# A change to a kernel

A Trainium2 kernel in raw Bass. Each change is traced through the code before it is run; then its result is given, and at the end why.

## The inputs

From the reference program:

~~~python
kernel_name = 'mk_gnn_ffn_d2_gnn_r32_bdd3d2'
~~~

The reference program's inputs, by name, type and shape:

~~~text
x: float32 [256, 512]
src: int32 [8192]
dst: int32 [8192]
L0_gnn_weight: float32 [512, 512]
L0_gnn_bias: float32 [512]
L0_ffn_g_w: float32 [64, 512]
L0_ffn_gate_bias: float32 [64]
L0_ffn_w1: float32 [66, 512, 64]
L0_ffn_w2: float32 [66, 64, 512]
L0_ffn_w3: float32 [66, 512, 64]
L1_gnn_W_l: float32 [512, 512]
L1_gnn_W_r: float32 [512, 512]
L1_gnn_b: float32 [512]
L1_ffn_ln_scale: float32 [512]
L1_ffn_ln_bias: float32 [512]
L1_ffn_shared_in_w: float32 [2048, 512]
L1_ffn_shared_out_w: float32 [512, 1024]
L1_ffn_shared_out_b: float32 [512]
L1_ffn_expert_in_w: float32 [2048, 512]
L1_ffn_expert_out_weight: float32 [8, 512, 1024]
L1_ffn_expert_out_bias: float32 [8, 512]
L1_ffn_group_gate_w: float32 [2, 512]
L1_ffn_expert_gate_w: float32 [8, 512]
L1_ffn_group_bias: float32 [2]
L1_ffn_expert_bias: float32 [8]
~~~

## The kernel

This version passes the check below. Parts that the changes do not touch are left out, as marked.

~~~python
from contextlib import ExitStack
import concourse.bass as bass
from concourse import mybir
F32 = mybir.dt.float32
F32R = mybir.dt.float32r
BF16 = mybir.dt.bfloat16
I32 = mybir.dt.int32
U32 = mybir.dt.uint32
ALU = mybir.AluOpType
ACT = mybir.ActivationFunctionType
AX = mybir.AxisListType
P = 128
TOKENS, FEATURES, EDGES = 256, 512, 8192
TILES = TOKENS // P
CHUNKS = FEATURES // P
EDGE_COLS = EDGES // P
LN_EPS = 1e-5
EXPERTS, TOP_K, PAIRS, ROUTED_PAIRS = 64, 6, 33, 32
UNITS, HIDDEN_CHUNKS, EXPERTS1, GROUPS = 16, 8, 8, 2
GATES1 = EXPERTS1 + GROUPS
SLOTS = 4
SLAB_W = 2048
PAIR_W = 1536
UNIT_W = 1024
GCN_SLAB = 0
PAIR_SLAB = 1
SAGE_R_SLAB = PAIR_SLAB + PAIRS
SAGE_L_SLAB = SAGE_R_SLAB + 1
IN_SLAB = SAGE_L_SLAB + 1
IN_SLABS = UNITS // 2
OUT_SLAB = IN_SLAB + IN_SLABS
OUT_SLABS = 2 + 2 * EXPERTS1
SLABS = OUT_SLAB + OUT_SLABS
HOT_COLS, HOT_BUFS = 4, 4
HOT_GROUPS = EDGE_COLS // HOT_COLS
ACT_GROUPS = 2
DVE_GROUPS = HOT_GROUPS - ACT_GROUPS
LOOP_FIRST, LOOP_ROUNDS = 3, 6
LOOP_END = LOOP_FIRST + LOOP_ROUNDS * SLOTS
BIG = 1e30
def slab_width(s):
    return PAIR_W if PAIR_SLAB <= s < SAGE_R_SLAB else SLAB_W
def used_value(s):
    return s + 1 if s < IN_SLAB else s + 1 - IN_SLABS
def build(nc, x_in, src_in, dst_in, gcn_w_in, gcn_b_in, pairs_in, gates_in, gate_bias_in,
          sage_r_in, sage_l_in, sage_b_in, ln_scale_in, ln_bias_in, units_in, outs_in, out_bias_in,
          gate1_bias_in, out):
    with ExitStack() as ctx:
        def sb(name, shape, dt=F32):
            return ctx.enter_context(nc.sbuf_tensor(name, shape, dt))
        def sem(name):
            return ctx.enter_context(nc.semaphore(name))
# ... lines 53 to 55 left out
        gates = sb("gates", [P, CHUNKS, P])
        gates_hi = sb("gates_hi", [P, CHUNKS, P], F32R)
# ... lines 58 to 65 left out
        iota_i = sb("iota_i", [P, TOKENS], I32)
        iota_b = sb("iota_b", [P, TOKENS, HOT_COLS], BF16)
# ... lines 68 to 72 left out
        ident_r = sb("ident_r", [P, P], F32R)
        edges_i = sb("edges_i", [P, 2, EDGE_COLS], I32)
        edges_b = sb("edges_b", [P, 2, EDGE_COLS], BF16)
        edges_f = sb("edges_f", [P, 2, ACT_GROUPS * HOT_COLS])
        hot_slots = range(2, SLOTS)
        hot = [raw[slot][:].bitcast(BF16).rearrange("p (b e n j) -> p b e n j", e=2, n=TOKENS, j=HOT_COLS)[:, b]
               for slot in hot_slots for b in range(HOT_BUFS // len(hot_slots))]
        count_t = sb("count_t", [P, TILES, TOKENS])
        both_ways = sb("both_ways", [P, TILES, TOKENS])
# ... lines 82 to 88 left out
        resid = sb("resid", [P, TILES, FEATURES])
        hot_act = [sb("hot_act", [P, 2, TOKENS, HOT_COLS], BF16),
                   resid[:].rearrange("p t f -> p (t f)").bitcast(BF16).rearrange("p (e n j) -> p e n j", e=2, j=HOT_COLS)]
        z = sb("z", [P, TILES, FEATURES])
        zT_hi = sb("zT_hi", [P, CHUNKS, TOKENS], F32R)
# ... lines 94 to 135 left out
        bank = [ctx.enter_context(nc.psum_tensor(f"bank{i}", [P, 512], F32)) for i in range(8)]
        y = bank[0:2]
        gate_ps = bank[2:4]
        up_ps = bank[4:6]
        misc = bank[6:8]
        pair_banks = [(gate_ps[0], up_ps[0]), (gate_ps[1], up_ps[1]), (y[0], y[1]), (misc[0], misc[1])]
        edges_in, x_in_s, consts_in = sem("edges_in"), sem("x_in"), sem("consts_in")
        raw_in = [sem(f"raw_in{i}") for i in range(SLOTS)]
        hi_done, gcn_lo_done, lo_done = sem("hi_done"), sem("gcn_lo_done"), sem("lo_done")
        slab_used = sem("slab_used")
        gates_hi_done, gates_lo_done = sem("gates_hi_done"), sem("gates_lo_done")
        pool_const, pool_chain, pad_done = sem("pool_const"), sem("pool_chain"), sem("pad_done")
        selectors_done = sem("selectors_done")
        x1_hi_done, x1_lo_done, x2_copied = sem("x1_hi_done"), sem("x1_lo_done"), sem("x2_copied")
        bias_added = sem("bias_added")
        var_ready, rstd_ready, z_ready = sem("var_ready"), sem("rstd_ready"), sem("z_ready")
        transposed, zT_hi_done, zT_lo_done = sem("transposed"), sem("zT_hi_done"), sem("zT_lo_done")
        affine_in, scaled = sem("affine_in"), sem("scaled")
        hot_ready, hot_used = sem("hot_ready"), sem("hot_used")
        edges_f_ready, distance_done, act_hot_ready = sem("edges_f_ready"), sem("distance_done"), sem("act_hot_ready")
        count_copied, count_flipped = sem("count_copied"), sem("count_flipped")
        deg_ready, dinv_ready = sem("deg_ready"), sem("dinv_ready")
        u_hi_done, u_lo_done = sem("u_hi_done"), sem("u_lo_done")
        u_ps_ready, gcn_ready = sem("u_ps_ready"), sem("gcn_ready")
        logitsT_ready, logitsT_copied = sem("logitsT_ready"), sem("logitsT_copied")
        logits_ready, max_ready, exp_ready = sem("logits_ready"), sem("max_ready"), sem("exp_ready")
        comb_ready, comb_hi_done, comb_lo_done = sem("comb_ready"), sem("comb_hi_done"), sem("comb_lo_done")
        combT_ps, combT_ready, rows_in = sem("combT_ps"), sem("combT_ready"), sem("rows_in")
        up_ready, silu_done, glu_done = sem("up_ready"), sem("silu_done"), sem("glu_done")
        spread, g_done, g_hi_done, g_lo_done = sem("spread"), sem("g_done"), sem("g_hi_done"), sem("g_lo_done")
        agg_ready = sem("agg_ready")
        sage_ready = sem("sage_ready")
        logits1_ready = sem("logits1_ready")
        exp1_in, exp1_done = sem("exp1_in"), sem("exp1_done")
        count1_ready, count1T_ps, count1T_ready = sem("count1_ready"), sem("count1T_ps"), sem("count1T_ready")
        shared_ready, expert_ready, added = sem("shared_ready"), sem("expert_ready"), sem("added")
        dve_chain = sem("dve_chain")
        result_ready, stored = sem("result_ready"), sem("stored")
        block = ctx.enter_context(nc.Block())
        def g_parts(p):
            return 2 if p == PAIRS - 1 else p % 2
        def tile_of(a, t):
            return a[:, :, t * P:(t + 1) * P]
        def low_wait(eng, s):
            eng.wait_ge(lo_done, s)
        @block.sync
        def _(sp):
            def load(slot, source, width):
                sp.dma_start(raw[slot][:, 0:width], source).then_inc(raw_in[slot], 16)
            sp.dma_start(edges_i[:, 0, :], src_in.rearrange("(p j) -> p j", p=P)).then_inc(edges_in, 16)
            sp.dma_start(edges_i[:, 1, :], dst_in.rearrange("(p j) -> p j", p=P)).then_inc(edges_in, 16)
            sp.dma_start(x[:], x_in.rearrange("(t p) f -> p t f", p=P)).then_inc(x_in_s, 16)
            load(0, gcn_w_in, SLAB_W)
            for s in range(PAIR_SLAB, 2 * SLOTS):
                if s == hot_slots[0]:
                    sp.wait_ge(hot_used, HOT_GROUPS)
                elif s == SLOTS:
                    sp.wait_ge(gcn_lo_done, 1)
                elif s > SLOTS:
                    low_wait(sp, s - SLOTS)
                load(s % SLOTS, pairs_in[s - PAIR_SLAB], PAIR_W)
            with sp.Fori(0, 6) as i:
                for j in range(SLOTS):
                    s = 2 * SLOTS + SLOTS * i + j
                    low_wait(sp, s - SLOTS)
                    load(j, pairs_in[bass.ds(s - PAIR_SLAB, 1), :, :].rearrange("a p w -> p (a w)"), PAIR_W)
            sp.wait_ge(deg_ready, TILES)
            sp.dma_start(ln_scale, ln_scale_in.partition_broadcast(P)).then_inc(affine_in, 16)
            sp.dma_start(ln_bias, ln_bias_in.partition_broadcast(P)).then_inc(affine_in, 16)
            for s in range(8 * SLOTS, 12 * SLOTS):
                low_wait(sp, s - SLOTS)
                if s < SAGE_R_SLAB:
                    load(s % SLOTS, pairs_in[s - PAIR_SLAB], PAIR_W)
                elif s == SAGE_R_SLAB:
                    load(s % SLOTS, sage_r_in, SLAB_W)
                elif s == SAGE_L_SLAB:
                    load(s % SLOTS, sage_l_in, SLAB_W)
                elif s < OUT_SLAB:
                    load(s % SLOTS, units_in[s - IN_SLAB], SLAB_W)
                else:
                    load(s % SLOTS, outs_in[s - OUT_SLAB], SLAB_W)
            with sp.Fori(0, 3) as i:
                for j in range(SLOTS):
                    s = 12 * SLOTS + SLOTS * i + j
                    low_wait(sp, s - SLOTS)
                    load(j, outs_in[bass.ds(s - OUT_SLAB, 1), :, :].rearrange("a p w -> p (a w)"), SLAB_W)
            for s in range(15 * SLOTS, SLABS):
                low_wait(sp, s - SLOTS)
                load(s % SLOTS, outs_in[s - OUT_SLAB], SLAB_W)
            for t in range(TILES):
                sp.wait_ge(result_ready, t + 1)
                sp.dma_start(out[t * P:(t + 1) * P, :], resid[:, t, :]).then_inc(stored, 16)
            sp.wait_ge(stored, 16 * TILES)
        @block.gpsimd
        def _(pool):
            chain = [0]
            def link(ins):
                chain[0] += 1
                ins.then_inc(pool_chain, 1)
                pool.wait_ge(pool_chain, chain[0])
            link(nc.gpsimd.iota(iota_i[:], [[1, TOKENS]], base=0, channel_multiplier=0))
            nc.gpsimd.tensor_copy(iota_b[:], iota_i[:].unsqueeze(2).to_broadcast([P, TOKENS, HOT_COLS])).then_inc(pool_const, 1)
            link(nc.gpsimd.memset(ident[:], 0.0))
            nc.gpsimd.affine_select(out=ident[:], in_=ident[:], compare_op=ALU.not_equal, fill=1.0, base=0,
                                    pattern=[[-1, P]], channel_multiplier=1).then_inc(pool_const, 1)
            link(nc.gpsimd.memset(minus_half[:], -0.5))
            nc.gpsimd.memset(gates[:], 0.0).then_inc(pad_done, 1)
            def inverse_roots(n):
                for t in range(TILES):
                    pool.wait_ge(var_ready, TILES * (n - 1) + t + 1)
                    nc.gpsimd.tensor_tensor(rstd[:, t:t + 1], var_eps[:, t:t + 1], minus_half[:, t:t + 1],
                                            ALU.pow).then_inc(rstd_ready, 1)
            inverse_roots(1)
            pool.wait_ge(hi_done, GCN_SLAB + 1)
            nc.gpsimd.tensor_tensor(w_lo[0][:], raw[0][:], w_hi[0][:].bitcast(F32), ALU.subtract).then_inc(gcn_lo_done, 1)
            nc.gpsimd.tensor_copy(iota_f[:], iota_i[:, 0:EXPERTS]).then_inc(pool_const, 1)
            link(nc.gpsimd.memset(diag[:], 0.0))
            nc.gpsimd.affine_select(out=diag[:], in_=diag[:], compare_op=ALU.not_equal, fill=1.0, base=0,
                                    pattern=[[P, TILES], [-1, TOKENS]], channel_multiplier=1).then_inc(pool_const, 1)
            link(nc.gpsimd.memset(pair_sel_f[:], 1.0))
            link(nc.gpsimd.affine_select(out=pair_sel_f[:, 0:64], in_=pair_sel_f[:, 0:64], compare_op=ALU.is_ge,
                                         fill=0.0, base=1, pattern=[[0, 64]], channel_multiplier=-1))
            link(nc.gpsimd.affine_select(out=pair_sel_f[:, 64:P], in_=pair_sel_f[:, 64:P], compare_op=ALU.is_ge,
                                         fill=0.0, base=-2, pattern=[[0, 64]], channel_multiplier=1))
            nc.gpsimd.tensor_copy(pair_sel[:], pair_sel_f[:]).then_inc(selectors_done, 1)
            nc.gpsimd.tensor_copy(ident_r[:], ident[:]).then_inc(selectors_done, 1)
            nc.gpsimd.memset(count1[:], 1.0).then_inc(pool_const, 1)
            pool.wait_ge(gates_hi_done, 1)
            nc.gpsimd.tensor_tensor(gates_lo[:], gates[:], gates_hi[:].bitcast(F32), ALU.subtract).then_inc(gates_lo_done, 1)
            pool.wait_ge(x_in_s, 16)
            pool.wait_ge(consts_in, 16 * 6)
            pool.wait_ge(hot_used, HOT_GROUPS)
            for t in range(TILES):
                nc.gpsimd.tensor_tensor(resid[:, t, :], x[:, t, :], gcn_b[:], ALU.add).then_inc(bias_added, 1)
            pool.wait_ge(deg_ready, TILES)
            nc.gpsimd.tensor_tensor(dinv[:], deg[:], minus_half[:], ALU.pow).then_inc(dinv_ready, 1)
            inverse_roots(2)
            inverse_roots(3)
            for t in range(TILES):
                pool.wait_ge(x2_copied, t + 1)
                nc.gpsimd.tensor_tensor(x[:, t, :], resid[:, t, :], sage_b[:], ALU.add).then_inc(bias_added, 1)
            inverse_roots(4)
        @block.scalar
        def _(act):
            act.dma_start(gcn_b[:], gcn_b_in.partition_broadcast(P)).then_inc(consts_in, 16)
            act.wait_ge(pad_done, 1)
            act.dma_start(gates[:, :, 0:EXPERTS + GATES1], gates_in).then_inc(consts_in, 16)
            nc.scalar.activation(table_load[:], minus_half[:], ACT.Copy)
            act.dma_start(gate_bias[:], gate_bias_in.partition_broadcast(P)).then_inc(consts_in, 16)
            act.dma_start(sage_b[:], sage_b_in.partition_broadcast(P)).then_inc(consts_in, 16)
            act.dma_start(gate1_bias[:], gate1_bias_in.partition_broadcast(P)).then_inc(consts_in, 16)
            act.dma_start(out_bias[:], out_bias_in).then_inc(consts_in, 16)
            def high(s, slot, width, used=None):
                act.wait_ge(raw_in[slot], (s - slot) * (16 // SLOTS) + 16)
                if used is not None:
                    act.wait_ge(slab_used, used)
                nc.scalar.activation(w_hi[slot][:, 0:width], raw[slot][:, 0:width], ACT.Copy).then_inc(hi_done, 1)
            def split_tile(n, t):
                act.wait_ge(transposed, TILES * n + t + 1)
                nc.scalar.activation(tile_of(zT_hi, t), misc[t][:].rearrange("p (c n) -> p c n", c=CHUNKS),
                                     ACT.Copy).then_inc(zT_hi_done, 1)
            def split_transposed(n):
                for t in range(TILES):
                    split_tile(n, t)
            def copy_logits(n):
                act.wait_ge(logitsT_ready, n)
                nc.scalar.activation(logitsT[:], misc[0][:, 0:TOKENS], ACT.Copy).then_inc(logitsT_copied, 1)
            high(0, 0, SLAB_W)
            split_transposed(0)
            act.wait_ge(consts_in, 16 * 6)
            nc.scalar.activation(gates_hi[:], gates[:], ACT.Copy).then_inc(gates_hi_done, 1)
            high(PAIR_SLAB, PAIR_SLAB, PAIR_W)
            act.wait_ge(pool_const, 1)
            act.wait_ge(edges_f_ready, 1)
            for n in range(ACT_GROUPS):
                for e in range(2):
                    for j in range(HOT_COLS):
                        col = n * HOT_COLS + j
                        last = nc.scalar.activation(hot_act[n][:, e, :, j], iota_b[:, :, 0], ACT.Abs,
                                                    bias=edges_f[:, e, col:col + 1], scale=-1.0)
                last.then_inc(distance_done, 1)
                act.wait_ge(distance_done, n + 1)
                nc.scalar.activation(hot_act[n][:], hot_act[n][:], ACT.Relu, bias=1.0, scale=-1.0).then_inc(act_hot_ready, 1)
            for t in range(TILES):
                act.wait_ge(hot_used, HOT_GROUPS)
                nc.scalar.activation(count_t[:, t, :], gate_ps[t][:, 0:TOKENS], ACT.Copy).then_inc(count_copied, 1)
            for t, ready in enumerate((u_ps_ready, slab_used)):
                act.wait_ge(ready, 1)
                act.wait_ge(dinv_ready, 1)
                nc.scalar.activation(u_hi[:, t, :], y[t][:], ACT.Copy, scale=dinv[:, t:t + 1]).then_inc(u_hi_done, 1)
            for s in range(PAIR_SLAB + 1, SLOTS):
                high(s, s, PAIR_W)
            split_transposed(1)
            copy_logits(1)
            def act_silu(k, q, source=None):
                act.wait_ge(up_ready, k + 1)
                nc.scalar.activation(silu[q][:], (source or gate_ps[q])[:, 0:TOKENS], ACT.Silu).then_inc(silu_done, 1)
            def act_g_high(k, q, dest=None):
                act.wait_ge(g_done, k + 1)
                nc.scalar.activation(g_hi[q][:] if dest is None else dest, g[q][:], ACT.Copy).then_inc(g_hi_done, 1)
            for t in range(TILES):
                act.wait_ge(max_ready, 1)
# ... lines 338 to 340 left out
            act.wait_ge(comb_ready, TILES)
            nc.scalar.activation(comb_parts[:, :, :, 0, :], comb_by_place, ACT.Copy).then_inc(comb_hi_done, 1)
            act_g_high(0, 0)
            act.wait_ge(combT_ps, 1)
            nc.scalar.activation(combT[:], misc[0][:, 0:TOKENS], ACT.Copy).then_inc(combT_ready, 1)
            act.wait_ge(combT_ready, 1)
            act.dma_start(comb_rows.bitcast(F32).rearrange("r (a n) -> r a n", n=TOKENS),
                          combT[:].bitcast(F32)).then_inc(rows_in, 16)
            act_silu(1, 1)
            high(4, 0, PAIR_W, used=1)
            act_g_high(1, 1)
            high(5, 1, PAIR_W, used=2)
            act_silu(2, 0)
            act_g_high(2, 0)
            high(6, 2, PAIR_W, used=3)
            with act.Fori(0, LOOP_ROUNDS) as i:
                for j in range(SLOTS):
                    p = SLOTS * i + (LOOP_FIRST + j)
                    act_silu(p, (LOOP_FIRST + j) % 2)
                    act_g_high(p, (LOOP_FIRST + j) % 2)
                    high(p + 4, (LOOP_FIRST + j) % SLOTS, PAIR_W, used=p + 1)
            for p in range(LOOP_END, PAIRS):
                act_silu(p, p % 2)
                act_g_high(p, p % 2, g_hi[g_parts(p)][:])
                if p < PAIRS - 2:
                    high(p + 4, (p + 4) % SLOTS, slab_width(p + 4), used=p + 1)
                if p < LOOP_END + TILES:
                    t = p - LOOP_END
                    nc.scalar.activation(x1_hi[:, t, :], resid[:, t, :], ACT.Copy).then_inc(x1_hi_done, 1)
            for s in (SAGE_L_SLAB, IN_SLAB):
                high(s, s % SLOTS, SLAB_W, used=used_value(s - SLOTS))
            for t in range(TILES):
                act.wait_ge(z_ready, 2 * TILES + t + 1)
                nc.scalar.activation(resid[:, t, :], y[t][:], ACT.Copy).then_inc(x2_copied, 1)
                split_tile(2, t)
            for b in range(2):
                act.wait_ge(agg_ready, b + 1)
                nc.scalar.activation(aggT_hi[:, 2 * b:2 * b + 2, :],
                                     gate_ps[b][:].rearrange("p (c n) -> p c n", c=2), ACT.Copy).then_inc(zT_hi_done, 1)
            high(IN_SLAB + 1, (IN_SLAB + 1) % SLOTS, SLAB_W, used=used_value(IN_SLAB - 3))
            for t, s in enumerate((IN_SLAB + 2, IN_SLAB + 3)):
                split_tile(3, t)
                high(s, s % SLOTS, SLAB_W, used=used_value(s - SLOTS))
            copy_logits(2)
            with act.Fori(0, IN_SLABS // SLOTS) as i:
                for j in range(SLOTS):
                    for v in range(2):
                        unit = (2 * SLOTS) * i + (2 * j + v)
                        act_silu(PAIRS + unit, (PAIRS + v) % 2, pair_banks[(2 * j + v) % 4][0])
                        act_g_high(PAIRS + unit, (PAIRS + v) % 2, hid_hi[:, bass.ds(unit * TOKENS, TOKENS)])
                    high(SLOTS * i + (IN_SLAB + SLOTS + j), (IN_SLAB + j) % SLOTS, SLAB_W)
            act.wait_ge(exp1_in, 1)
            nc.scalar.activation(p1[:], e1[:], ACT.Exp).then_inc(exp1_done, 1)
            high(12 * SLOTS, 0, SLAB_W, used=used_value(11 * SLOTS))
            act.wait_ge(count1T_ps, 1)
            nc.scalar.activation(count1T[:], misc[1][0:EXPERTS1 + 1, 0:TOKENS], ACT.Copy).then_inc(count1T_ready, 1)
            with act.Fori(0, 3) as i:
                for j in range(1, SLOTS + 1):
                    high(SLOTS * i + (12 * SLOTS + j), j % SLOTS, SLAB_W, used=SLOTS * i + used_value(11 * SLOTS + j))
            for s in range(15 * SLOTS + 1, SLABS):
                high(s, s % SLOTS, SLAB_W, used=used_value(s - SLOTS))
        @block.vector
        def _(dve):
            chain = [0]
            def link(ins):
                chain[0] += 1
                ins.then_inc(dve_chain, 1)
                dve.wait_ge(dve_chain, chain[0])
            def count(ins):
                chain[0] += 1
                ins.then_inc(dve_chain, 1)
                return chain[0]
            def done(value):
                dve.wait_ge(dve_chain, value)
            def norm_stats(source, t, factor=1.0, eps=LN_EPS):
                link(nc.vector.bn_stats(stats[:, t, :], source))
                link(nc.vector.bn_aggr(mean_var[:, t, :], stats[:, t, :]))
                nc.vector.tensor_scalar(var_eps[:, t:t + 1], mean_var[:, t, 1:2], factor, eps, ALU.mult,
                                        ALU.add).then_inc(var_ready, 1)
            def norm_apply(source, t, n):
                dve.wait_ge(rstd_ready, TILES * (n - 1) + t + 1)
                nc.vector.tensor_scalar(z[:, t, :], source, mean_var[:, t, 0:1], rstd[:, t:t + 1],
                                        ALU.subtract, ALU.mult).then_inc(z_ready, 1)
            def low(s, slot, width):
                dve.wait_ge(hi_done, s + 1)
                nc.vector.tensor_tensor(w_lo[slot][:, 0:width], raw[slot][:, 0:width],
                                        w_hi[slot][:, 0:width].bitcast(F32), ALU.subtract).then_inc(lo_done, 1)
            def low_transposed(n, tiles=range(TILES)):
                for t in tiles:
                    dve.wait_ge(zT_hi_done, TILES * (n if n < 3 else n + 1) + t + 1)
                    nc.vector.tensor_tensor(tile_of(zT_lo, t), misc[t][:].rearrange("p (c n) -> p c n", c=CHUNKS),
                                            tile_of(zT_hi, t).bitcast(F32), ALU.subtract).then_inc(zT_lo_done, 1)
            dve.wait_ge(edges_in, 32)
            link(nc.vector.tensor_copy(edges_b[:], edges_i[:]))
            def hot_group(group, b):
                nc.vector.tensor_tensor(
                    hot[b],
                    edges_b[:, :, group * HOT_COLS:(group + 1) * HOT_COLS].unsqueeze(2).to_broadcast([P, 2, TOKENS, HOT_COLS]),
                    iota_b[:].unsqueeze(1).to_broadcast([P, 2, TOKENS, HOT_COLS]), ALU.is_equal).then_inc(hot_ready, 1)
            dve.wait_ge(pool_const, 1)
            for b in range(HOT_BUFS):
                hot_group(b, b)
                if b == 0:
                    nc.vector.tensor_copy(edges_f[:], edges_i[:, :, DVE_GROUPS * HOT_COLS:]).then_inc(edges_f_ready, 1)
                if b == 1:
                    dve.wait_ge(x_in_s, 16)
                    for t in range(TILES):
                        norm_stats(x[:, t, :], t)
                elif b == 2:
                    for t in range(TILES):
                        norm_apply(x[:, t, :], t, 1)
            for group in range(HOT_BUFS, DVE_GROUPS):
                dve.wait_ge(hot_used, group - HOT_BUFS + 1)
                hot_group(group, group % HOT_BUFS)
                if group == HOT_BUFS + 1:
                    low_transposed(0)
            dve.wait_ge(pool_const, 4)
            for t in range(TILES):
                dve.wait_ge(count_copied, t + 1)
# ... lines 460 to 468 left out
            for t in range(TILES):
                dve.wait_ge(u_hi_done, t + 1)
                nc.vector.scalar_tensor_tensor(u_lo[:, t, :], y[t][:], dinv[:, t:t + 1], u_hi[:, t, :].bitcast(F32),
                                               ALU.mult, ALU.subtract).then_inc(u_lo_done, 1)
            low(PAIR_SLAB, PAIR_SLAB, PAIR_W)
            dve.wait_ge(bias_added, TILES)
            def add_gcn(t):
                dve.wait_ge(gcn_ready, t + 1)
                return nc.vector.scalar_tensor_tensor(resid[:, t, :], gate_ps[t][:], dinv[:, t:t + 1], resid[:, t, :],
                                                      ALU.mult, ALU.add)
# ... lines 479 to 485 left out
            low_transposed(1)
            low(PAIR_SLAB + 1, PAIR_SLAB + 1, PAIR_W)
            dve.wait_ge(logits_ready, 1)
            scores = misc[1][:, 0:TILES * P].rearrange("p (t e) -> p t e", e=P)[:, :, 0:EXPERTS]
# ... lines 490 to 541 left out
            def multiply(p, q):
                dve.wait_ge(silu_done, p + 1)
                nc.vector.tensor_tensor(glu[q][:], silu[q][:], up_ps[q][:, 0:TOKENS], ALU.mult).then_inc(glu_done, 1)
            def split_g(k, hi, lo, q):
                dve.wait_ge(g_hi_done, k + 1)
                nc.vector.tensor_tensor(lo, g[q][:], hi.bitcast(F32), ALU.subtract).then_inc(g_lo_done, 1)
            def weigh(p, q, parts=None):
                dve.wait_ge(spread, p)
                dve.wait_ge(glu_done, p)
                nc.vector.tensor_tensor(g[q][:], glu[q][:], misc[q][:, 0:TOKENS], ALU.mult).then_inc(g_done, 1)
                parts = q if parts is None else parts
                split_g(p, g_hi[parts][:], g_lo[parts][:], q)
# ... lines 554 to 610 left out
            nc.vector.tensor_tensor(
                logits1[:], misc[1][:, 0:TILES * P].rearrange("p (t e) -> p t e", e=P)[:, :, EXPERTS:EXPERTS + GATES1],
                gate1_bias[:].unsqueeze(1).to_broadcast([P, TILES, GATES1]), ALU.add).then_inc(logits1_ready, 1)
            with dve.Fori(0, IN_SLABS // SLOTS) as i:
                for j in range(SLOTS):
# ... lines 616 to 631 left out
            def spread_group(a, t):
                return a[:, t, :].unsqueeze(2).to_broadcast([P, GROUPS, EXPERTS1 // GROUPS])
            def by_group(a, t):
                return a[:, t, 0:EXPERTS1].rearrange("p (g e) -> p g e", g=GROUPS)
# ... lines 636 to 643 left out
            link(nc.vector.reciprocal(exp_rec[:], exp_sum[:]))
            link(nc.vector.tensor_tensor(p1[:], p1[:], exp_rec[:].unsqueeze(2).to_broadcast([P, TILES, EXPERTS1]), ALU.mult))
            link(nc.vector.tensor_scalar(group_pen[:], group_on[:], -1.0, None, ALU.add))
            for t in range(TILES):
# ... lines 648 to 651 left out
            for t in range(TILES):
                link(nc.vector.tensor_tensor(hits1[:, t, :, :],
                                             iota_f[:, 0:EXPERTS1].unsqueeze(1).to_broadcast([P, 2, EXPERTS1]),
                                             top_f[:, t, 0:2].unsqueeze(2).to_broadcast([P, 2, EXPERTS1]), ALU.is_equal))
            dve.wait_ge(pool_const, 5)
            nc.vector.tensor_tensor(count1[:, :, 0:EXPERTS1], hits1[:, :, 0, :], hits1[:, :, 1, :],
                                    ALU.add).then_inc(count1_ready, 1)
# ... lines 659 to 661 left out
            link(nc.vector.tensor_tensor(comb1[:], p1[:], count1[:, :, 0:EXPERTS1], ALU.mult))
            link(nc.vector.tensor_tensor(comb1[:], comb1[:], exp_rec[:].unsqueeze(2).to_broadcast([P, TILES, EXPERTS1]),
                                         ALU.mult))
            for s in (OUT_SLAB + 3, OUT_SLAB + 4, OUT_SLAB + 5):
                low(s, s % SLOTS, SLAB_W)
            for t in range(TILES):
                dve.wait_ge(shared_ready, t + 1)
                nc.vector.tensor_tensor(resid[:, t, :], resid[:, t, :], pair_banks[0][t][:], ALU.add).then_inc(added, 1)
            def add_expert(e, q, signal):
                for t in range(TILES):
                    if t == 0:
                        dve.wait_ge(expert_ready, e + 1)
                    else:
                        dve.wait_ge(slab_used, 2 * e + used_value(OUT_SLAB + 3))
                    dve.wait_ge(added, TILES * e + (t + 1))
                    nc.vector.scalar_tensor_tensor(resid[:, t, :], pair_banks[1 - q][t][:],
                                                   comb1[:, t, bass.ds(e, 1)], resid[:, t, :],
                                                   ALU.mult, ALU.add).then_inc(signal, 1)
            with dve.Fori(0, 3) as i:
                for q in range(2):
                    for v in range(2):
                        n = 2 + 2 * q + v
                        low(SLOTS * i + (12 * SLOTS + n), n % SLOTS, SLAB_W)
                    add_expert(2 * i + q, q, added)
            add_expert(EXPERTS1 - 2, 0, added)
            add_expert(EXPERTS1 - 1, 1, result_ready)
        @block.tensor
        def _(pe):
            def product(dest, left, right, start, stop):
                (lh, ll), (rh, rl) = left, right
                nc.tensor.matmul(dest, lh, rh, start=start, stop=False)
                nc.tensor.matmul(dest, lh, rl, start=False, stop=False)
                return nc.tensor.matmul(dest, ll, rh, start=False, stop=stop)
            def parts(a, index):
                return a[0][index], a[1][index]
            def keep_clock(dest, n):
                for _ in range(n):
                    nc.tensor.matmul(dest[:], gates_hi[:, 0, :], gates_hi[:].rearrange("p c n -> p (c n)"),
                                     start=True, stop=True)
            def transpose_tile(n, t):
                pe.wait_ge(z_ready, TILES * n + t + 1)
                for c in range(CHUNKS):
                    last = nc.tensor.transpose(misc[t][:, c * P:(c + 1) * P], z[:, t, c * P:(c + 1) * P], ident[:])
                last.then_inc(transposed, 1)
            def transpose_tokens(n):
                for t in range(TILES):
                    transpose_tile(n, t)
            activ, agg = (zT_hi, zT_lo), (aggT_hi, aggT_lo)
            def slab_wait(s):
                pe.wait_ge(hi_done, s + 1)
                low_wait(pe, s)
            def dense_tile(dest, left, slot, t, signal, chunks=range(CHUNKS)):
                for c in chunks:
                    last = product(dest[:], parts(left, (slice(None), c, slice(t * P, (t + 1) * P))),
                                   (w_hi[slot][:, c * FEATURES:(c + 1) * FEATURES],
                                    w_lo[slot][:, c * FEATURES:(c + 1) * FEATURES]), c == 0, c == CHUNKS - 1)
                if signal is not None:
                    last.then_inc(signal, 1)
            def gate_and_up(slot, offset, banks):
                for k, dest in enumerate(banks):
                    for c in range(CHUNKS):
                        at = offset + (k * CHUNKS + c) * P
                        last = product(dest[:, 0:TOKENS], (w_hi[slot][:, at:at + P], w_lo[slot][:, at:at + P]),
                                       parts(activ, (slice(None), c, slice(None))), c == 0, c == CHUNKS - 1)
                last.then_inc(up_ready, 1)
            def count_group(columns, start=False, stop=False):
                for j in range(HOT_COLS):
                    for t in range(TILES):
                        last = nc.tensor.matmul(gate_ps[t][:, 0:TOKENS], columns[:, 0, t * P:(t + 1) * P, j],
                                                columns[:, 1, :, j], start=start and j == 0,
                                                stop=stop and j == HOT_COLS - 1)
                last.then_inc(hot_used, 1)
            def count_act_group(n):
                pe.wait_ge(act_hot_ready, n + 1)
                count_group(hot_act[n], stop=n == ACT_GROUPS - 1)
            for group in range(DVE_GROUPS):
                if group == HOT_BUFS - 1:
                    pe.wait_ge(pool_const, 2)
                    transpose_tokens(0)
                elif group == HOT_BUFS + 2:
                    pe.wait_ge(zT_hi_done, 2)
                    pe.wait_ge(zT_lo_done, 2)
                    pe.wait_ge(hi_done, GCN_SLAB + 1)
                    pe.wait_ge(gcn_lo_done, 1)
                    dense_tile(y[0], activ, 0, 0, None, chunks=range(2))
                elif group == DVE_GROUPS - 4:
                    count_act_group(0)
                pe.wait_ge(hot_ready, group + 1)
                count_group(hot[group % HOT_BUFS], start=group == 0)
            count_act_group(1)
            dense_tile(y[0], activ, 0, 0, None, chunks=range(2, 3))
            for t in range(TILES):
                pe.wait_ge(count_copied, TILES)
                for s in range(TILES):
                    last = nc.tensor.transpose(up_ps[t][:, s * P:(s + 1) * P], count_t[:, s, t * P:(t + 1) * P], ident[:])
                last.then_inc(count_flipped, 1)
            dense_tile(y[0], activ, 0, 0, u_ps_ready, chunks=range(3, CHUNKS))
            dense_tile(y[1], activ, 0, 1, slab_used)
            pe.wait_ge(deg_ready, TILES)
            for s in range(TILES):
                for part, ready in ((u_hi, u_hi_done), (u_lo, u_lo_done)):
                    pe.wait_ge(ready, s + 1)
                    for t in range(TILES):
                        last_part = s == TILES - 1 and part is u_lo
                        done = nc.tensor.matmul(gate_ps[t][:], adj[:, s, t * P:(t + 1) * P], part[:, s, :],
                                                start=s == 0 and part is u_hi, stop=last_part)
                        if last_part:
                            done.then_inc(gcn_ready, 1)
            pe.wait_ge(gates_hi_done, 1)
            keep_clock(y[0], 16)
            transpose_tile(1, 0)
# ... lines 773 to 776 left out
            def router(parts_made):
                pe.wait_ge(zT_hi_done, parts_made)
                pe.wait_ge(zT_lo_done, parts_made)
                for c in range(CHUNKS):
                    last = product(misc[0][:, 0:TOKENS], parts((gates_hi, gates_lo), (slice(None), c, slice(None))),
                                   parts(activ, (slice(None), c, slice(None))), c == 0, c == CHUNKS - 1)
                last.then_inc(logitsT_ready, 1)
            def router_flip(n):
                pe.wait_ge(logitsT_copied, n)
                for t in range(TILES):
                    last = nc.tensor.transpose(misc[1][:, t * P:(t + 1) * P], logitsT[:, t * P:(t + 1) * P], ident[:])
                last.then_inc(logits_ready, 1)
            router(4)
            def pair_in(p, slot, q):
                slab_wait(p + PAIR_SLAB)
                gate_and_up(slot, 0, (gate_ps[q], up_ps[q]))
            def pair_spread(p, q):
                nc.tensor.matmul(misc[q][:, 0:TOKENS], pair_sel[:], comb_rows[:, bass.ds((p - 1) * TOKENS, TOKENS)],
                                 start=True, stop=True).then_inc(spread, 1)
            def pair_out(p, slot, q, start=False, stop=False):
                pe.wait_ge(g_lo_done, p + 1)
                for t in range(TILES):
                    last = product(y[t][:], (g_hi[q][:, t * P:(t + 1) * P], g_lo[q][:, t * P:(t + 1) * P]),
                                   (w_hi[slot][:, 2 * FEATURES:PAIR_W], w_lo[slot][:, 2 * FEATURES:PAIR_W]), start, stop)
                last.then_inc(slab_used, 1)
                return last
            router_flip(1)
            pair_in(0, PAIR_SLAB, 0)
            pair_in(1, 2, 1)
            pe.wait_ge(comb_hi_done, 1)
            pe.wait_ge(comb_lo_done, 1)
            for t in range(TILES):
                last = nc.tensor.transpose(misc[0][:, t * P:(t + 1) * P],
                                           comb_parts[:, t].rearrange("p k part a -> p (k part a)").bitcast(F32), ident[:])
            last.then_inc(combT_ps, 1)
            pair_out(0, 1, 0, start=True)
            pair_in(2, 3, 0)
# ... lines 814 to 822 left out
            with pe.Fori(0, LOOP_ROUNDS) as i:
                for j in range(SLOTS):
                    p = SLOTS * i + (LOOP_FIRST + j)
                    slot = (LOOP_FIRST + j + PAIR_SLAB) % SLOTS
                    q = (LOOP_FIRST + j) % 2
                    pair_in(p + 1, (slot + 1) % SLOTS, 1 - q)
# ... lines 829 to 851 left out
            for b in range(2):
                for c in (2 * b, 2 * b + 1):
                    for s in range(TILES):
                        at = (c % 2) * TOKENS
                        last = nc.tensor.matmul(gate_ps[b][:, at:at + TOKENS], z[:, s, c * P:(c + 1) * P],
                                                count_t[:, s, :], start=s == 0, stop=s == TILES - 1)
                last.then_inc(agg_ready, 1)
            pe.wait_ge(zT_lo_done, 6)
            r_slot, l_slot = SAGE_R_SLAB % SLOTS, SAGE_L_SLAB % SLOTS
# ... lines 861 to 884 left out
            def hidden(unit, t):
                at = unit * TOKENS + t * P
                return hid_hi[:, at:at + P], hid_lo[:, at:at + P]
            def out_half(first_unit, dest, s, slot, half, stop=True, ready=None, between=None):
                slab_wait(s + half)
                for t in range(TILES):
# ... lines 891 to 895 left out
                    if t == 0 and ready is not None:
                        last.then_inc(ready, 1)
                    if t == 0 and between is not None:
                        between()
                last.then_inc(slab_used, 1)
            def expert_half(s, slot, q, half, between=None):
                out_half(HIDDEN_CHUNKS, pair_banks[1 - q], s, slot, half, ready=expert_ready if half == 1 else None,
                         between=between)
            def flip_counts():
                pe.wait_ge(count1_ready, 1)
                for n in range(TILES):
                    last = nc.tensor.transpose(misc[1][:, n * P:(n + 1) * P], count1[:, n, :], ident[:])
                last.then_inc(count1T_ps, 1)
            def add_biases(dest):
                pe.wait_ge(count1T_ready, 1)
                for t in range(TILES):
                    nc.tensor.matmul(dest[t][:], count1T[:, t * P:(t + 1) * P], out_bias[:], start=False,
                                     stop=True).then_inc(shared_ready, 1)
# ... lines 914 to 930 left out
_OUT = ((TOKENS, FEATURES), "float32")
def _slabs(**a):
    import numpy as np
    def chunks(w):
        k, n = w.shape
        return w.reshape(k // P, P, n).transpose(1, 0, 2).reshape(P, -1)
    def pair_in(w):
        return w.reshape(PAIRS, 2, CHUNKS, P, 64).transpose(0, 3, 2, 1, 4).reshape(PAIRS, P, -1)
    def units(w):
        return w.reshape(2, HIDDEN_CHUNKS, P, CHUNKS, P).transpose(1, 4, 0, 3, 2).reshape(HIDDEN_CHUNKS, P, -1)
    def outs(w):
        e = w.shape[0]
        return w.transpose(0, 2, 1).reshape(e, 2, CHUNKS, P, FEATURES).transpose(0, 1, 3, 2, 4).reshape(2 * e, P, -1)
# ... lines 944 to 959 left out
def kernel(**inputs):
# ... lines 961 to 965 left out
    for name, a in _slabs(**{k: np.asarray(v) for k, v in inputs.items()}).items():
        a = np.ascontiguousarray(a)
        arrays[f"in_{name}"] = a
        args.append(nc.dram_tensor(f"in_{name}", a.shape, mybir.dt.from_np(a.dtype), kind="ExternalInput").ap())
    args.append(nc.dram_tensor("out", _OUT[0], mybir.dt.from_np(np.dtype(_OUT[1])), kind="ExternalOutput").ap())
# ... lines 971 to 973 left out
~~~

## The check

Each version is built for the chip and then run in the instruction-level simulator with its race detector on. The run must end, and the outputs must be finite and agree with the reference within bounds. A version can fail by a data race, a semaphore race, a deadlock, NaN or inf, wrong values, a read of memory that it has not written, or a refusal by the build. The simulator fills memory that was never written with NaN and refuses most reads of bytes that still belong to an earlier tile.

## Change 1, to the kernel above

~~~diff
--- before.py
+++ after.py
@@ -151,7 +151,9 @@
         var_ready, rstd_ready, z_ready = sem("var_ready"), sem("rstd_ready"), sem("z_ready")
         transposed, zT_hi_done, zT_lo_done = sem("transposed"), sem("zT_hi_done"), sem("zT_lo_done")
         affine_in, scaled = sem("affine_in"), sem("scaled")
+        iota_b_done = sem("iota_b_done")
         hot_ready, hot_used = sem("hot_ready"), sem("hot_used")
+        act_hot_used = sem("act_hot_used")
         edges_f_ready, distance_done, act_hot_ready = sem("edges_f_ready"), sem("distance_done"), sem("act_hot_ready")
         count_copied, count_flipped = sem("count_copied"), sem("count_flipped")
         deg_ready, dinv_ready = sem("deg_ready"), sem("dinv_ready")
@@ -183,12 +185,11 @@
             def load(slot, source, width):
                 sp.dma_start(raw[slot][:, 0:width], source).then_inc(raw_in[slot], 16)
             sp.dma_start(edges_i[:, 0, :], src_in.rearrange("(p j) -> p j", p=P)).then_inc(edges_in, 16)
-            sp.dma_start(edges_i[:, 1, :], dst_in.rearrange("(p j) -> p j", p=P)).then_inc(edges_in, 16)
             sp.dma_start(x[:], x_in.rearrange("(t p) f -> p t f", p=P)).then_inc(x_in_s, 16)
             load(0, gcn_w_in, SLAB_W)
             for s in range(PAIR_SLAB, 2 * SLOTS):
                 if s == hot_slots[0]:
-                    sp.wait_ge(hot_used, HOT_GROUPS)
+                    sp.wait_ge(hot_used, DVE_GROUPS)
                 elif s == SLOTS:
                     sp.wait_ge(gcn_lo_done, 1)
                 elif s > SLOTS:
@@ -233,8 +234,7 @@
                 chain[0] += 1
                 ins.then_inc(pool_chain, 1)
                 pool.wait_ge(pool_chain, chain[0])
-            link(nc.gpsimd.iota(iota_i[:], [[1, TOKENS]], base=0, channel_multiplier=0))
-            nc.gpsimd.tensor_copy(iota_b[:], iota_i[:].unsqueeze(2).to_broadcast([P, TOKENS, HOT_COLS])).then_inc(pool_const, 1)
+            nc.gpsimd.iota(iota_i[:], [[1, TOKENS]], base=0, channel_multiplier=0).then_inc(pool_const, 1)
             link(nc.gpsimd.memset(ident[:], 0.0))
             nc.gpsimd.affine_select(out=ident[:], in_=ident[:], compare_op=ALU.not_equal, fill=1.0, base=0,
                                     pattern=[[-1, P]], channel_multiplier=1).then_inc(pool_const, 1)
@@ -264,7 +264,7 @@
             nc.gpsimd.tensor_tensor(gates_lo[:], gates[:], gates_hi[:].bitcast(F32), ALU.subtract).then_inc(gates_lo_done, 1)
             pool.wait_ge(x_in_s, 16)
             pool.wait_ge(consts_in, 16 * 6)
-            pool.wait_ge(hot_used, HOT_GROUPS)
+            pool.wait_ge(act_hot_used, ACT_GROUPS)
             for t in range(TILES):
                 nc.gpsimd.tensor_tensor(resid[:, t, :], x[:, t, :], gcn_b[:], ALU.add).then_inc(bias_added, 1)
             pool.wait_ge(deg_ready, TILES)
@@ -277,6 +277,7 @@
             inverse_roots(4)
         @block.scalar
         def _(act):
+            act.dma_start(edges_i[:, 1, :], dst_in.rearrange("(p j) -> p j", p=P)).then_inc(edges_in, 16)
             act.dma_start(gcn_b[:], gcn_b_in.partition_broadcast(P)).then_inc(consts_in, 16)
             act.wait_ge(pad_done, 1)
             act.dma_start(gates[:, :, 0:EXPERTS + GATES1], gates_in).then_inc(consts_in, 16)
@@ -300,24 +301,30 @@
             def copy_logits(n):
                 act.wait_ge(logitsT_ready, n)
                 nc.scalar.activation(logitsT[:], misc[0][:, 0:TOKENS], ACT.Copy).then_inc(logitsT_copied, 1)
-            high(0, 0, SLAB_W)
-            split_transposed(0)
-            act.wait_ge(consts_in, 16 * 6)
-            nc.scalar.activation(gates_hi[:], gates[:], ACT.Copy).then_inc(gates_hi_done, 1)
-            high(PAIR_SLAB, PAIR_SLAB, PAIR_W)
-            act.wait_ge(pool_const, 1)
-            act.wait_ge(edges_f_ready, 1)
-            for n in range(ACT_GROUPS):
+            def distances(n):
                 for e in range(2):
                     for j in range(HOT_COLS):
                         col = n * HOT_COLS + j
                         last = nc.scalar.activation(hot_act[n][:, e, :, j], iota_b[:, :, 0], ACT.Abs,
                                                     bias=edges_f[:, e, col:col + 1], scale=-1.0)
                 last.then_inc(distance_done, 1)
+            def act_hot_group(n):
                 act.wait_ge(distance_done, n + 1)
                 nc.scalar.activation(hot_act[n][:], hot_act[n][:], ACT.Relu, bias=1.0, scale=-1.0).then_inc(act_hot_ready, 1)
-            for t in range(TILES):
-                act.wait_ge(hot_used, HOT_GROUPS)
+            act.wait_ge(iota_b_done, 1)
+            act.wait_ge(edges_f_ready, 1)
+            distances(0)
+            high(0, 0, SLAB_W)
+            split_transposed(0)
+            act_hot_group(0)
+            act.wait_ge(consts_in, 16 * 6)
+            nc.scalar.activation(gates_hi[:], gates[:], ACT.Copy).then_inc(gates_hi_done, 1)
+            distances(1)
+            act_hot_group(1)
+            high(PAIR_SLAB, PAIR_SLAB, PAIR_W)
+            for t in range(TILES):
+                act.wait_ge(hot_used, DVE_GROUPS)
+                act.wait_ge(act_hot_used, ACT_GROUPS)
                 nc.scalar.activation(count_t[:, t, :], gate_ps[t][:, 0:TOKENS], ACT.Copy).then_inc(count_copied, 1)
             for t, ready in enumerate((u_ps_ready, slab_used)):
                 act.wait_ge(ready, 1)
@@ -430,6 +437,8 @@
                     dve.wait_ge(zT_hi_done, TILES * (n if n < 3 else n + 1) + t + 1)
                     nc.vector.tensor_tensor(tile_of(zT_lo, t), misc[t][:].rearrange("p (c n) -> p c n", c=CHUNKS),
                                             tile_of(zT_hi, t).bitcast(F32), ALU.subtract).then_inc(zT_lo_done, 1)
+            dve.wait_ge(pool_const, 1)
+            nc.vector.tensor_copy(iota_b[:], iota_i[:].unsqueeze(2).to_broadcast([P, TOKENS, HOT_COLS])).then_inc(iota_b_done, 1)
             dve.wait_ge(edges_in, 32)
             link(nc.vector.tensor_copy(edges_b[:], edges_i[:]))
             def hot_group(group, b):
@@ -437,7 +446,7 @@
                     hot[b],
                     edges_b[:, :, group * HOT_COLS:(group + 1) * HOT_COLS].unsqueeze(2).to_broadcast([P, 2, TOKENS, HOT_COLS]),
                     iota_b[:].unsqueeze(1).to_broadcast([P, 2, TOKENS, HOT_COLS]), ALU.is_equal).then_inc(hot_ready, 1)
-            dve.wait_ge(pool_const, 1)
+            dve.wait_ge(iota_b_done, 1)
             for b in range(HOT_BUFS):
                 hot_group(b, b)
                 if b == 0:
@@ -724,16 +733,16 @@
                         last = product(dest[:, 0:TOKENS], (w_hi[slot][:, at:at + P], w_lo[slot][:, at:at + P]),
                                        parts(activ, (slice(None), c, slice(None))), c == 0, c == CHUNKS - 1)
                 last.then_inc(up_ready, 1)
-            def count_group(columns, start=False, stop=False):
+            def count_group(columns, used, start=False, stop=False):
                 for j in range(HOT_COLS):
                     for t in range(TILES):
                         last = nc.tensor.matmul(gate_ps[t][:, 0:TOKENS], columns[:, 0, t * P:(t + 1) * P, j],
                                                 columns[:, 1, :, j], start=start and j == 0,
                                                 stop=stop and j == HOT_COLS - 1)
-                last.then_inc(hot_used, 1)
+                last.then_inc(used, 1)
             def count_act_group(n):
                 pe.wait_ge(act_hot_ready, n + 1)
-                count_group(hot_act[n], stop=n == ACT_GROUPS - 1)
+                count_group(hot_act[n], act_hot_used, stop=n == ACT_GROUPS - 1)
             for group in range(DVE_GROUPS):
                 if group == HOT_BUFS - 1:
                     pe.wait_ge(pool_const, 2)
@@ -744,10 +753,10 @@
                     pe.wait_ge(hi_done, GCN_SLAB + 1)
                     pe.wait_ge(gcn_lo_done, 1)
                     dense_tile(y[0], activ, 0, 0, None, chunks=range(2))
-                elif group == DVE_GROUPS - 4:
+                elif group == DVE_GROUPS - 5:
                     count_act_group(0)
                 pe.wait_ge(hot_ready, group + 1)
-                count_group(hot[group % HOT_BUFS], start=group == 0)
+                count_group(hot[group % HOT_BUFS], hot_used, start=group == 0)
             count_act_group(1)
             dense_tile(y[0], activ, 0, 0, None, chunks=range(2, 3))
             for t in range(TILES):
~~~

### Trace

1. The hunks in order.
 - New semaphores `iota_b_done` and `act_hot_used`.
 - SP: the load of `edges_i[:, 1, :]` leaves; the wait before slot 2 becomes `hot_used >= DVE_GROUPS`.
 - Pool: `iota` increments `pool_const` itself; the `iota_b` copy leaves; the wait before `resid` becomes `act_hot_used >= ACT_GROUPS`.
 - ACT: the second edge load comes first; the one-hot work splits into `distances` and `act_hot_group` and moves earlier; `high(PAIR_SLAB)` moves behind it; the `count_t` copy waits on both used semaphores.
 - DVE: it writes `iota_b` from `iota_i`; its wait before `hot_group` becomes `iota_b_done`.
 - PE: `count_group` takes a semaphore; ACT group 0 is counted at group 9 instead of 10 (`DVE_GROUPS` = 16 - 2 = 14).

2. Edge loads. `edges_in` gets 16 from SP and 16 from ACT, into disjoint rows of `edges_i`. Could 32 be met with one load unfinished? The Trainium skill states that only a DMA's full 16 means landed. Only two DMAs use this semaphore and the only printed wait is 32, so both must be complete. ACT may issue a plain DMA, and nothing precedes it on that queue, so no wait can hold it back.

3. `pool_const`. The increments are now: iota 1, `ident` select 2, `iota_f` 3, `diag` 4, `count1` 5. The waits are DVE 1, PE 2, DVE 4, DVE 5. Could the select supply the first count before the iota? Between them stands `link(nc.gpsimd.memset(ident[:], 0.0))`, which waits for the memset on all cores; each core takes the FIFO in order, so iota has finished by then. The numbering is intact.

4. Does Pool's `iota_f` copy read `iota_i` without order, now that iota has lost its link? The chain is: iota, `pool_const` 1, DVE `wait_ge(pool_const, 1)`, DVE `norm_stats`, `var_ready`, Pool `inverse_roots(1)` waiting for `var_ready` 1 and 2, and only then `tensor_copy(iota_f...)`. A semaphore path therefore joins writer and reader, independent of core timing.

5. `iota_b`. DVE waits `pool_const >= 1`, copies int32 `iota_i` broadcast to [128, 256, 4] bf16, and increments `iota_b_done`. The readers are `hot_group` after `dve.wait_ge(iota_b_done, 1)` and ACT `distances` after `act.wait_ge(iota_b_done, 1)`. The copy has one SBUF input and an SBUF output and starts at partition 0, so it is legal and never an A of the DVE hang rule. Values 0 to 255 are exact in bf16. The copy does not touch `dve_chain`, so the `link` counts keep their values.

6. `edges_f`. DVE writes it after `hot_group(0, 0)`: source columns 56 to 63, eight columns for 2 x 4. ACT waits `edges_f_ready >= 1` once before both `distances` calls, which index columns 0 to 3 and 4 to 7. `edges_b` and `edges_f` follow `edges_in >= 32`. All is written before read.

7. ACT one-hot trips. `distances(0)` writes eight slices of `hot_act[0]`; the eighth raises `distance_done` to 1. After `high(0)` and `split_transposed(0)`, `act_hot_group(0)` waits 1 and applies Relu in place, `act_hot_ready` 1. `distances(1)` writes `resid`'s bytes and raises 2; `act_hot_group(1)` waits 2. Since ACT is strict FIFO, the eighth slice's completion covers the other seven. No increment of group 1 can satisfy the wait of group 0, because it is issued after that wait.

8. Does moving `distances(0)` ahead of `high(0)` close a cycle? It needs DVE through hot group 0 only; DVE needs iota and the edges. `high(0)` needs the weight load. `split_transposed(0)` needs PE at group 3, which needs hot groups 0 to 2, `ident` and `z`; `z` needs Pool's `inverse_roots(1)`, which needs `var_ready` from DVE's b = 1 trip. None needs ACT beyond the issued DMA; Pool reaches the roots without ACT. DVE group 4 waits `hot_used` 1, and group 5's `low_transposed(0)` waits `zT_hi_done` from ACT, whose predecessors are satisfied. PE group 6 needs `gcn_lo_done`, from Pool after `hi_done` 1. PE group 9 needs `act_hot_ready` 1, which follows `split_transposed(0)`. ACT group 1 needs only `consts_in` 96, six DMAs already issued. No cycle forms.

9. Ring of hot buffers. DVE group 4 waits `hot_used` 1 (buffer 0 freed by group 0); group 9 waits 6 (group 5 freed buffer 1); group 13 waits 10 (group 9 freed buffer 1). With ACT counts removed, each value maps to exactly one DVE group, so moving the ACT group to 9 cannot release a buffer early.

10. Slots 2 and 3. SP loads slot 2 after `hot_used >= 14`, meaning every matmul reading `hot` is finished; slot 3 follows the same wait. ACT buffers are `hot_act[0]` and `resid`, not `raw`, so the two missing counts protect nothing there.

11. `resid`. `hot_act[1]` occupies 2 x 256 x 4 x 2 = 4096 bytes, all of `resid`'s 4096. Pool writes it after `act_hot_used >= 2`, the last matmul of `count_act_group(1)`, itself behind `act_hot_ready` 2. Writers and readers in `resid` are done.

12. PSUM. `start` stays only at group 0, j = 0, per bank `gate_ps[t]`; `stop` is in ACT group 1, still last. ACT reads after `hot_used >= 14` and `act_hot_used >= 2`; 14 and 2 are exactly the totals PE produces. No printed wait for 16 on `hot_used` remains.

13. `high(PAIR_SLAB)` moved: `hi_done` still goes 1 for slab 0, 2 for slab 1; DVE `low(PAIR_SLAB)` waits 2. `ln_scale` and `ln_bias` are views whose backing is left out; their load waits `deg_ready`, whose writer is also left out, behind the `count_copied` waits printed, so any reuse of `iota_b` or `hot_act` would still follow all their readers.

14. Weighing. No step ended in a fault. The riskiest new access is ACT's early read of `iota_b` and `edges_f`, closed by `act.wait_ge(iota_b_done, 1)` and `act.wait_ge(edges_f_ready, 1)`. Next is Pool's overwrite of `resid`, closed by `pool.wait_ge(act_hot_used, ACT_GROUPS)`. The forecast is a pass.

Verdict before the run: it passes the check (chance of passing: 91 in 100).

### Result

The version passed the check.

## Why change 1 passed

A near version failed with a data race:

~~~text
RaceCondition: Single-core race (core 0)
WRITE(raw2) without proper synchronization with prior op READ(raw2) which is PE instruction #96, but this WRITE is only synchronized with PE instructions through #94.
Prior Instruction I-1483 :  PE Matmult out=[dt.float32@bank3_set:[[512, 128], [1, 256]]] in=[dt.bfloat16@raw2_set+3072:[[4096, 128], [4, 256]], dt.bfloat16@raw2_set+2560:[[4096, 128], [4, 128]]] start_tensor_calc=False stop_tensor_calc=False tile_size=(128, 128) tile_position=(0, 0) 
[cut]
~~~

From that version to this one (the hunks that bear on the fault; 3 others are left out):

~~~diff
--- before.py
+++ after.py
@@ -154,4 +154,5 @@
         iota_b_done = sem("iota_b_done")
         hot_ready, hot_used = sem("hot_ready"), sem("hot_used")
+        act_hot_used = sem("act_hot_used")
         edges_f_ready, distance_done, act_hot_ready = sem("edges_f_ready"), sem("distance_done"), sem("act_hot_ready")
         count_copied, count_flipped = sem("count_copied"), sem("count_flipped")
@@ -732,5 +734,5 @@
                                        parts(activ, (slice(None), c, slice(None))), c == 0, c == CHUNKS - 1)
                 last.then_inc(up_ready, 1)
-            def count_group(columns, start=False, stop=False):
+            def count_group(columns, used, start=False, stop=False):
                 for j in range(HOT_COLS):
                     for t in range(TILES):
@@ -738,8 +740,8 @@
                                                 columns[:, 1, :, j], start=start and j == 0,
                                                 stop=stop and j == HOT_COLS - 1)
-                last.then_inc(hot_used, 1)
+                last.then_inc(used, 1)
             def count_act_group(n):
                 pe.wait_ge(act_hot_ready, n + 1)
-                count_group(hot_act[n], stop=n == ACT_GROUPS - 1)
+                count_group(hot_act[n], act_hot_used, stop=n == ACT_GROUPS - 1)
             for group in range(DVE_GROUPS):
                 if group == HOT_BUFS - 1:
@@ -755,5 +757,5 @@
                     count_act_group(0)
                 pe.wait_ge(hot_ready, group + 1)
-                count_group(hot[group % HOT_BUFS], start=group == 0)
+                count_group(hot[group % HOT_BUFS], hot_used, start=group == 0)
             count_act_group(1)
             dense_tile(y[0], activ, 0, 0, None, chunks=range(2, 3))
~~~

The easiest place to break is the ring of four hot buffers. DVE waits `hot_used >= group - HOT_BUFS + 1`, so group 13 waits 10 before it rewrites buffer 1, last read by group 9. The change moves `count_act_group(0)` from before group 10 to before group 9.

In the near version ACT groups still raise `hot_used`. Groups 0 to 8 give 9, ACT group 0 gives 10, and group 13 may write while group 9 is still being read. The message fits: PE instructions through ACT group 0 are 24 + 8 transposes + 24 + 6 dense matmuls + 24 + 8 = 94, so #96 is group 9's second matmul, j = 0, t = 1. Its operands at 2560 and 3072 lie in buffer 1 (2048 onward), and bank3 is `gate_ps[1]`. The writer is not named; likely it is DVE's `hot_group(13, 1)`.

`count_group(hot_act[n], act_hot_used, ...)` keeps ACT increments out, so 10 means group 9 is finished. In the kernel before, the shared semaphore was safe because ACT group 0 came after group 9's increment. The rule comes from the code: where only the reading engine's matmuls raise the semaphore, a count stands for a buffer only if the increment that raises the semaphore to it is that of the buffer's last reading group or a later one.

On a chip. No chip run of this version is shown, and a pass in the simulator leaves that open.

The trace in hindsight. The forecast was right. Step 9 decided it: with waits 1, 6 and 10 for groups 4, 9 and 13, it saw that removing ACT counts makes each value belong to one DVE group and that moving the ACT group to 9 is then harmless. It did not state that the shared semaphore would fail at exactly value 10. Step 13 rested on left-out lines for the `ln_scale` backing and the writer of `deg_ready`. The pass settles, for the simulator, the doubts about the moved `iota_b` copy, the ACT order and the `resid` overwrite.

To carry over. When a second producer's work is moved earlier among increments of a semaphore that a buffer ring counts, recount at each ring wait which increment reaches its value, up to the last group, or check that the second producer has its own semaphore.
